# Normalised residual self-attention, eight-head stage then single-head stage, batch of eight

A Trainium2 kernel in raw Bass, and a series of changes to it. Each change is traced through the code, then its result is given.

After the eight-head stage, `one_head` runs a prologue and then a loop of eight trips, each with `BODY` = 16 steps, two halves (`u`) of eight row tiles. In step m the tensor engine forms scores two tiles ahead, transposes `probs[m % 2]` and accumulates products. The vector engine takes row maxima and reciprocals and writes the `LO` rests of the transposes, the scalar engine takes exponentials, divides and makes the `HI` copies, and gpsimd splits the projections of the next half into high and low parts. One PSUM tensor, `misc`, serves the average, the projections and the output in turn, at fixed `(tile, place)` slots of the tensor engine's loop. Counting semaphores alone order the engines and the DMAs, and each trip subtracts what it consumed.

## The inputs

The reference program's inputs, by name, type and shape:

~~~text
x: float32 [8, 128, 32, 32]
L0_conv_gn_w: float32 [128]
L0_conv_gn_b: float32 [128]
L0_conv_qkv_w: float32 [384, 128]
L0_conv_qkv_b: float32 [384]
L0_conv_proj_w: float32 [128, 128]
L0_conv_proj_b: float32 [128]
L1_conv_gamma: float32 [128]
L1_conv_beta: float32 [128]
L1_conv_w_qkv: float32 [384, 128]
L1_conv_b_qkv: float32 [384]
L1_conv_w_proj: float32 [128, 128]
L1_conv_b_proj: float32 [128]
L2_conv_gn_gamma: float32 [128]
L2_conv_gn_beta: float32 [128]
L2_conv_wq: float32 [128, 128]
L2_conv_bq: float32 [128]
L2_conv_wk: float32 [128, 128]
L2_conv_bk: float32 [128]
L2_conv_wv: float32 [128, 128]
L2_conv_bv: float32 [128]
L2_conv_wp: float32 [128, 128]
L2_conv_bp: float32 [128]
L3_conv_gamma: float32 [128]
L3_conv_beta: float32 [128]
L3_conv_wq: float32 [128, 128]
L3_conv_bq: float32 [128]
L3_conv_wk: float32 [128, 128]
L3_conv_bk: float32 [128]
L3_conv_wv: float32 [128, 128]
L3_conv_bv: float32 [128]
L3_conv_wo: float32 [128, 128]
L3_conv_bo: float32 [128]
~~~

## The kernel

This version passes the check below. Parts that the changes do not touch are left out, as marked.

~~~python
from contextlib import ExitStack
import concourse.bass as bass
from concourse import mybir
ALU = mybir.AluOpType
ACT = mybir.ActivationFunctionType
AX = mybir.AxisListType
F32 = mybir.dt.float32
BF16 = mybir.dt.bfloat16
F32R = mybir.dt.float32r
P = 128
T = 1024
B = 8
HALF = 512
TILES = T // P
GROUP = 4
HEADS = 8
CH = P // HEADS
QUAD = 4
TERMS = 6
KS = TERMS * CH
KM = KS + 3
W_Q, W_K, W_V, W_GAMMA, W_BETA, W_BQ, W_BK = 0, P, 2 * P, 3 * P, 3 * P + 1, 3 * P + 2, 3 * P + 3
NG = 3 * P + 4
W_P, W_BP = NG, NG + P
NO = P + 1
# ... lines 26 to 38 left out
class Own:
    def __init__(self, eng, sem):
        self.eng, self.sem, self.n = eng, sem, 0
    def mark(self, instruction):
        instruction.then_inc(self.sem, 1)
        self.n += 1
    def wait(self):
        self.eng.wait_ge(self.sem, self.n)
    def done(self, instruction):
        self.mark(instruction)
        self.wait()
    def drain(self):
        self.eng.sem_inc(self.sem, -self.n)
        self.n = 0
def many_heads(nc, ctx0, x, w, bv, out):
    EPS = 1e-5
    GROUPS = 2 * TILES
    UNITS = QUAD * TILES
    MH = UNITS // 2
    AVG, MAX1, K0, K1, Q0, Q1, V0, V1, MAX0, O0, O1 = 0, 1, 3, 4, 5, 6, 8, 9, 12, 14, 15
    PAIRS = 2 * B // 2
    CONSTS = 13
    ctx = ExitStack()
    with ctx:
        def sb(name, shape, dt=F32):
            return ctx.enter_context(nc.sbuf_tensor("h_" + name, shape, dt))
        def psum(name, shape):
            return ctx.enter_context(nc.psum_tensor("h_" + name, shape, F32))
        def sem(name):
            return ctx0.enter_context(nc.semaphore("h_" + name))
# ... lines 69 to 72 left out
        den_dram = nc.dram_tensor("den_dram", (HEADS, T), F32).ap()
        rden_dram = nc.dram_tensor("rden_dram", (HEADS, T), F32).ap()
# ... lines 75 to 142 left out
        def _(sp):
            def load_g(row, layer):
                sp.dma_start(x_in[:, :], row).then_inc(load_dma, 16)
                sp.dma_start(wg[:, :], w[layer, :, 0:NG]).then_inc(load_dma, 16)
                sp.dma_start(bvb[:, :], bv[layer, :, :].to_broadcast([P, P])).then_inc(load_dma, 16)
            def replicate(par, u):
                sp.wait_ge(parts_ready, 2 * u + 1)
# ... lines 150 to 160 left out
            def gather(quad):
                sp.dma_start(den_dram[quad * QUAD:(quad + 1) * QUAD, :], av[quad][CH:P:32, :]).then_inc(av_dma, 16)
                for j in range(QUAD):
                    to = (quad * QUAD + j) * CH
                    sp.dma_start(num[to:to + CH, :], av[quad][32 * j:32 * j + CH, :]).then_inc(av_dma, 16)
# ... lines 166 to 193 left out
            def spread():
                sp.dma_start(rden_dram.rearrange("h (p t) -> (h p) t", p=CH), rden[:, :]).then_inc(den_dma, 16)
                sp.wait_ge(den_dma, 16)
                sp.dma_start(rrep[:, :], rden_dram.rearrange("h (a t) -> h a t", a=1).to_broadcast([HEADS, CH, T])).then_inc(den_dma, 16)
                sp.wait_ge(load_dma, 16)
                sp.sem_inc(load_dma, -16)
                sp.wait_ge(den_dma, 32)
                sp.sem_inc(den_dma, -32)
                sp.sem_inc(o_in, 1)
# ... lines 203 to 233 left out
        def _(pool):
# ... lines 235 to 247 left out
            def split(n, which):
                pool.wait_ge(evacuated, n)
                tt, whole, (lead, middle, last) = nc.gpsimd.tensor_tensor, full[which][:, :], (parts[which][:, p, :] for p in range(3))
                own.done(tt(middle, whole, lead, ALU.subtract))
                own.done(tt(rest[:, :], whole, lead, ALU.subtract))
                own.done(tt(last, rest[:, :], middle, ALU.subtract))
                pool.sem_inc(parts_ready, 1)
            def stage_g(u):
                pool.wait_ge(coef_ready, u + 1)
                tt = nc.gpsimd.tensor_tensor
                own.done(tt(co[:, 4:5], co[:, 1:2], exponent[:, :], ALU.pow))
                own.done(tt(co[:, 2:3], co[:, 4:5], wg[:, W_GAMMA:W_GAMMA + 1], ALU.mult))
                own.done(tt(co[:, 5:6], gs[:, 0:1], co[:, 2:3], ALU.mult))
                tt(co[:, 3:4], wg[:, W_BETA:W_BETA + 1], co[:, 5:6], ALU.subtract).then_inc(scale_ready, 1)
                split(2 * u + 1, "k")
                split(2 * u + 2, "q")
            def normalise(n):
                pool.wait_ge(o_in, n)
                nc.gpsimd.tensor_tensor(attn[:, :], num[:, :], rrep[:, :], ALU.mult).then_inc(attn_ready, 1)
            def split_max(n, th):
                pool.wait_ge(nmax_ready, n)
                new, to = nmax[:, th * MH:(th + 1) * MH], nparts[th]
                own.done(nc.gpsimd.tensor_scalar(to[:, 0, :], new, 1.0, None, ALU.mult))
                own.done(nc.gpsimd.tensor_tensor(nrest[:, :], new, to[:, 0, :], ALU.subtract))
                own.done(nc.gpsimd.tensor_scalar(to[:, 1, :], nrest[:, :], 1.0, None, ALU.mult))
                own.done(nc.gpsimd.tensor_tensor(to[:, 2, :], nrest[:, :], to[:, 1, :], ALU.subtract))
                pool.sem_inc(nparts_ready, 1)
# ... lines 275 to 296 left out
        def _(dve):
            own = Own(dve, dve_own)
            def statistics(n):
                dve.wait_ge(g_in, n)
                for c in range(2):
                    own.mark(nc.vector.bn_stats(bst[:, c, :], x_in[:, c * HALF:(c + 1) * HALF]))
                own.wait()
                own.done(nc.vector.bn_aggr(mv[:, :], bst[:, :, :]))
                own.mark(nc.vector.tensor_copy(st2[:, 0:1], mv[:, 0:1]))
                nc.vector.scalar_tensor_tensor(out=st2[:, 1:2], in0=mv[:, 0:1], scalar=mv[:, 0:1], in1=mv[:, 1:2],
                                               op0=ALU.mult, op1=ALU.add).then_inc(stats_ready, 1)
            def coefficients(n):
                dve.wait_ge(misc_for_dve, n)
                own.done(nc.vector.tensor_copy(gs[:, :], misc[:, 0:2]))
                dve.sem_inc(misc_dve, 1)
                own.done(nc.vector.scalar_tensor_tensor(out=co[:, 0:1], in0=gs[:, 0:1], scalar=gs[:, 0:1],
                                                        in1=gs[:, 1:2], op0=ALU.mult, op1=ALU.subtract))
                nc.vector.tensor_scalar(co[:, 1:2], co[:, 0:1], -1.0, EPS, ALU.mult, ALU.add).then_inc(coef_ready, 1)
            def values(n, par, c, last=None):
                dve.wait_ge(misc_for_dve, n)
                nc.vector.tensor_tensor(
                    vT[par][:, 4 * c:4 * c + 4, :, 0:CH],
                    misc[:, :].rearrange("p (s h c) -> p s h c", s=4, h=HEADS),
                    bvb[:, :].rearrange("p (a h c) -> p a h c", a=1, h=HEADS).to_broadcast([P, 4, HEADS, CH]),
                    ALU.add).then_inc(misc_dve, 1)
            def invert(n):
                dve.wait_ge(den_ready, n)
                nc.vector.reciprocal(rden[:, :], den[:, :]).then_inc(rden_ready, 1)
            def output(n, c):
                dve.wait_ge(misc_for_dve, n)
                own.done(nc.vector.scalar_tensor_tensor(
                    out=y[:, c * HALF:(c + 1) * HALF], in0=misc[:, :], scalar=wo[:, P:P + 1],
                    in1=x_res[:, c * HALF:(c + 1) * HALF], op0=ALU.add, op1=ALU.add))
                if c == 0:
                    dve.sem_inc(misc_dve, 1)
                dve.sem_inc(y_ready, 1)
            def maximum(n, unit):
                dve.wait_ge(scores_ready, n + 1)
                reduce = nc.vector.tensor_reduce(nmax[:, unit:unit + 1], s_ps[n % 2][:, :, :], AX.XY, ALU.max, negate=True)
                if unit % MH != MH - 1:
                    reduce.then_inc(max_done, 1)
                else:
                    own.done(reduce)
                    dve.sem_inc(max_done, 1)
                    dve.sem_inc(nmax_ready, 1)
# ... lines 342 to 387 left out
        def _(act):
            own = Own(act, act_own)
            def evacuate(n, which, c, hold=False):
                act.wait_ge(misc_for_act, n)
                bias = wg[:, W_BQ:W_BQ + 1] if which == "q" else wg[:, W_BK:W_BK + 1]
                cols = slice(c * HALF, (c + 1) * HALF)
                own.mark(nc.scalar.activation(full[which][:, cols], misc[:, :], ACT.Identity, bias=bias))
            def leading(which, c):
                cols = slice(c * HALF, (c + 1) * HALF)
                own.mark(nc.scalar.copy(parts[which][:, 0, cols], full[which][:, cols]))
            def normalise(c):
                cols = slice(c * HALF, (c + 1) * HALF)
                nc.scalar.activation(h[:, cols], x_in[:, cols], ACT.Identity, bias=co[:, 3:4],
                                     scale=co[:, 2:3]).then_inc(h_ready, 1)
            def max_rows(n, th):
                act.wait_ge(misc_for_act, n)
                own.mark(nc.scalar.copy(mrow[th][:, :], misc_bf[0:3 * MH, 0:P]))
            def send_max_rows(step, th):
                own.wait()
                act.sem_inc(misc_act, 1)
                par, quad = step // 2 % 2, step % 2
                act.dma_start(qrep[par][KS:KM, th, quad * QUAD:(quad + 1) * QUAD, :],
                              mrow[th][:, :]).then_inc(mrow_dma, 16)
            def sums(n, quad, th):
                act.wait_ge(pv_done, n + 2)
                own.mark(nc.scalar.copy(av[quad][:, th * HALF:(th + 1) * HALF], pv_ps[:, :]))
# ... lines 414 to 431 left out
            with act.Fori(0, PAIRS):
                for s in range(4):
# ... lines 434 to 436 left out
                    for k in range(GROUPS):
                        g = GROUPS * s + k
                        act.wait_ge(pv_done, g + 1)
                        for j in range(QUAD):
                            n = QUAD * g + j
                            act.wait_ge(st_ready, n + 1)
                            nc.scalar.activation(probs[g % 2][:, j, :], st_ps[j % 2][:, :], ACT.Exp,
                                                 scale=1.0 / CH ** 0.5).then_inc(exp_done, 1)
                            if j == 0 and k - 1 in order:
                                if k - 1 == MAX1:
# ... lines 447 to 488 left out
        def _(pe):
            def project(c, column, ready):
                nc.tensor.matmul(misc[:, :], wg[:, column:column + P], h[:, c * HALF:(c + 1) * HALF],
                                 start=True, stop=True).then_inc(ready, 1)
            def project_values(c):
                for n in range(4):
                    t = 4 * c + n
                    last = nc.tensor.matmul(misc[:, n * P:(n + 1) * P], h[:, t * P:(t + 1) * P],
                                            wg[:, W_V:W_V + P], start=True, stop=True)
                last.then_inc(misc_for_dve, 1)
            def project_output(c):
                nc.tensor.matmul(misc[:, :], wo[:, 0:P], attn[:, c * HALF:(c + 1) * HALF],
                                 start=True, stop=True).then_inc(misc_for_dve, 1)
            def average():
                nc.tensor.matmul(misc[:, 0:2], gmat[:, :], st2[:, :], start=True, stop=True).then_inc(misc_for_dve, 1)
            def transpose_max(th):
                nc.tensor.transpose(misc_bf[0:3 * MH, 0:P], nparts[th][:, :, :].rearrange("p a b -> p (a b)"),
                                    ident[:, :]).then_inc(misc_for_act, 1)
            def row_scores(n, par, quad, unit, halves=(0, 1)):
                th, head, tile = unit // MH, quad * QUAD + unit % MH // (TILES // 2), unit % (TILES // 2)
                for c in halves:
                    last = nc.tensor.matmul(s_ps[n % 2][:, c, :], qrep[par][0:KS, th, head, tile * P:(tile + 1) * P],
                                            krep[par][0:KS, head, c * HALF:(c + 1) * HALF], start=True, stop=True)
                if 1 in halves:
                    last.then_inc(scores_ready, 1)
# ... lines 514 to 516 left out
            average()
            pe.wait_ge(misc_dve, 1)
            pe.wait_ge(h_ready, 2)
            project(0, W_K, misc_for_act)
# ... lines 521 to 527 left out
            project_values(0)
            pe.wait_ge(misc_dve, 2)
            project_values(1)
            pe.wait_ge(misc_dve, 3)
            pe.wait_ge(rep_ready, 1)
            for unit in range(UNITS):
# ... lines 534 to 545 left out
            with pe.Fori(0, PAIRS):
                for s in range(4):
# ... lines 548 to 553 left out
                    def products(k):
                        g = GROUPS * s + k
                        pe.wait_ge(exp_done, QUAD * (g + 1))
                        if k % TILES == 0:
                            pe.wait_ge(pv_free, 2 * s + k // TILES + 1)
                        for j in range(QUAD):
                            last = nc.tensor.matmul(pv_ps[32 * j:32 * j + 32, :],
                                                    vT[par][:, k % TILES, quad * QUAD + j, :], probs[g % 2][:, j, :],
                                                    start=(k % TILES == 0), stop=(k % TILES == TILES - 1))
                        last.then_inc(pv_done, 1)
                    def in_shared_bank(k):
                        if k == MAX1:
                            if quad == 0:
                                pe.wait_ge(misc_dve, d + 1)
                            pe.wait_ge(nparts_ready, 2 * s + 1)
                            transpose_max(1)
                        elif k == MAX0:
                            if quad == 0:
                                pe.wait_ge(misc_dve, d + 3)
                            else:
                                pe.wait_ge(misc_act, a + 8)
# ... lines 575 to 598 left out
                        elif k == V1:
                            pe.wait_ge(misc_dve, d + 2)
                            project_values(1)
                        elif k == O0:
# ... lines 603 to 605 left out
                        elif k == O1:
                            pe.wait_ge(misc_dve, d + 4)
                            project_output(1)
                    def m_unit(unit, half):
                        if half == 0:
                            pe.wait_ge(max_done, UNITS * s + unit + 1)
                        row_scores(unit, mpar, mquad, unit, (half,))
# ... lines 613 to 642 left out
                pe.sem_inc(misc_act, -16)
                pe.sem_inc(misc_dve, -8)
                pe.sem_inc(h_ready, -4)
                pe.sem_inc(nparts_ready, -8)
                pe.sem_inc(attn_ready, -2)
            pe.wait_ge(mrow_dma, 16)
            pe.wait_ge(misc_act, 1)
            pe.wait_ge(attn_ready, 1)
            project_output(0)
            pe.wait_ge(misc_dve, 1)
            project_output(1)
def one_head(nc, ctx0, w, bv, out):
    EPS = 1e-6
    SCALE = float(P) ** -0.5
    HT = TILES // 2
    PAIRS = 2 * B // 2
    BODY = 2 * TILES
    AVG, O0, K0, K1, Q0, V0, O1, Q1, V1 = (0, 1), (1, 0), (1, 2), (2, 2), (3, 2), (4, 1), (5, 1), (6, 2), (7, 1)
    HI, LO = 0, 1
    ctx = ExitStack()
    with ctx:
        def sb(name, shape, dt=F32):
            return ctx.enter_context(nc.sbuf_tensor("o_" + name, shape, dt))
        def psum(name, shape):
            return ctx.enter_context(nc.psum_tensor("o_" + name, shape, F32))
        def sem(name):
            return ctx0.enter_context(nc.semaphore("o_" + name))
        q = [sb(f"q{i}", [P, 2, T], F32R) for i in range(2)]
        k = [sb(f"k{i}", [P, 2, T], F32R) for i in range(2)]
        vT = [sb(f"vT{i}", [P, 2, TILES, P], F32R) for i in range(2)]
        full = {"q": sb("qf", [P, T]), "k": sb("kf", [P, T]), "v": sb("vf", [P, T])}
        probs = [sb(f"probs{i}", [P, T]) for i in range(2)]
        pT = [sb(f"pT{i}", [P, 2, TILES, HALF], F32R) for i in range(2)]
        x_in = sb("x_in", [P, T])
        x_res = sb("x_res", [P, T])
        wg = [sb(f"wg{i}", [P, NG]) for i in range(2)]
        bvb = [sb(f"bvb{i}", [P, P]) for i in range(2)]
        wo = sb("wo", [P, NO])
        h = sb("h", [P, T])
# ... lines 682 to 693 left out
        bias = sb("bias", [P, 2])
        rsum = sb("rsum", [P, 2])
        rinv = sb("rinv", [P, 2])
        s_ps = [psum(f"s{i}", [P, 2, HALF]) for i in range(2)]
        t_ps = [psum(f"t{i}", [P, HT, P]) for i in range(2)]
        pv_ps = psum("pv", [P, HALF])
        misc = psum("misc", [P, HALF])
        consts = sem("consts")
        CONSTS = 10
        zeros = sem("zeros")
        s_ready = sem("s_ready")
        bias_ready = sem("bias_ready")
        exp_ready = sem("exp_ready")
        rinv_ready = sem("rinv_ready")
        p_ready = sem("p_ready")
        t_ready = sem("t_ready")
        hi_ready = sem("hi_ready")
        t_free = sem("t_free")
        pv_ready = sem("pv_ready")
        attn_ready = sem("attn_ready")
        misc_act = sem("misc_act")
        misc_dve = sem("misc_dve")
        misc_for_act = sem("misc_for_act")
        misc_for_dve = sem("misc_for_dve")
        kq_full = sem("kq_full")
        v_full = sem("v_full")
        kq_parts = sem("kq_parts")
        v_parts = sem("v_parts")
        stats_ready = sem("stats_ready")
        coef_ready = sem("coef_ready")
        scale_ready = sem("scale_ready")
        h_ready = sem("h_ready")
        x_dma = sem("x_dma")
        w_dma = [sem(f"w_dma{i}") for i in range(2)]
        o_dma = sem("o_dma")
        x_used = sem("x_used")
        w_used = sem("w_used")
        y_ready = sem("y_ready")
        act_own, dve_own, pool_own = sem("act_own"), sem("dve_own"), sem("pool_own")
        block = ctx.enter_context(nc.Block())
        @block.sync
        def _(sp):
            def load_weights(par, layer):
                sp.dma_start(wg[par][:, :], w[layer, :, 0:NG]).then_inc(w_dma[par], 16)
                sp.dma_start(bvb[par][:, :], bv[layer, :, :].to_broadcast([P, P])).then_inc(w_dma[par], 16)
            sp.dma_start(x_in[:, :], out[0, :, :]).then_inc(x_dma, 16)
            load_weights(0, 2)
            load_weights(1, 2)
            sp.dma_start(x_res[:, :], out[B - 1, :, :]).then_inc(o_dma, 48)
            sp.wait_ge(x_used, 1)
            sp.sem_inc(x_used, -1)
            sp.dma_start(x_in[:, :], out[1, :, :]).then_inc(x_dma, 16)
            with sp.Fori(0, PAIRS) as pair:
                for u in range(2):
                    i = 2 * pair + u
                    sp.wait_ge(w_used, u + 1)
                    load_weights(u, ((i + 2) // B + 2) % 4)
                    sp.wait_ge(x_used, u + 1)
                    sp.dma_start(x_in[:, :], out[(i + 2) % B, :, :]).then_inc(x_dma, 16)
                    sp.wait_ge(y_ready, 2 * (u + 1))
                    sp.dma_start(out[(i + B - 1) % B, :, :], y[:, :]).then_inc(o_dma, 16)
                    sp.dma_start(x_res[:, :], out[i % B, :, :]).then_inc(o_dma, 16)
                    sp.dma_start(wo[:, :], w[i // B + 2, :, W_P:W_P + NO]).then_inc(o_dma, 16)
                sp.sem_inc(w_used, -2)
                sp.sem_inc(x_used, -2)
                sp.sem_inc(y_ready, -4)
            sp.wait_ge(y_ready, 2)
            sp.dma_start(out[B - 1, :, :], y[:, :]).then_inc(o_dma, 16)
            sp.wait_ge(o_dma, 16)
        @block.gpsimd
        def _(pool):
            own = Own(pool, pool_own)
            set_up_constants(nc, pool, gmat, ident_bf, consts)
            n = 5
            for part, value in ((exponent[:, :], -0.5), (wo[:, :], 0.0), (attn[:, :], 0.0), (vT[1][:, :, :, :].bitcast(F32), 0.0)):
                pool.wait_ge(consts, n)
                nc.gpsimd.memset(part, value).then_inc(consts, 1)
                n += 1
            pool.wait_ge(consts, n)
            nc.gpsimd.tensor_scalar(ident[:, :], ident_bf[:, :], 1.0, None, ALU.mult).then_inc(consts, 1)
            def coefficients(n, par):
                pool.wait_ge(w_dma[par], 32)
                pool.wait_ge(coef_ready, n)
                tt = nc.gpsimd.tensor_tensor
                own.done(tt(co[:, 4:5], co[:, 1:2], exponent[:, :], ALU.pow))
                own.done(tt(co[:, 2:3], co[:, 4:5], wg[par][:, W_GAMMA:W_GAMMA + 1], ALU.mult))
                own.done(tt(co[:, 5:6], gs[:, 0:1], co[:, 2:3], ALU.mult))
                tt(co[:, 3:4], wg[par][:, W_BETA:W_BETA + 1], co[:, 5:6], ALU.subtract).then_inc(scale_ready, 1)
            def split(source, hi, lo, ready):
                own.done(nc.gpsimd.tensor_copy(hi, source))
                nc.gpsimd.tensor_tensor(lo, source, hi.bitcast(F32), ALU.subtract).then_inc(ready, 1)
            def split_kq(n, operand, name, c):
                pool.wait_ge(kq_full, n)
                cols = slice(c * HALF, (c + 1) * HALF)
                split(full[name][:, cols], operand[:, HI, cols], operand[:, LO, cols], kq_parts)
            def split_v(n, par, c):
                pool.wait_ge(v_full, n)
                tiles = slice(c * HT, (c + 1) * HT)
                split(full["v"][:, c * HALF:(c + 1) * HALF].rearrange("p (s c) -> p s c", s=HT),
                      vT[par][:, HI, tiles, :], vT[par][:, LO, tiles, :], v_parts)
            def stage_g(u, par):
                coefficients(u + 1, par)
                split_kq(4 * u + 1, k[par], "k", 0)
                split_kq(4 * u + 2, k[par], "k", 1)
                split_kq(4 * u + 3, q[par], "q", 0)
                split_v(2 * u + 1, par, 0)
                split_kq(4 * u + 4, q[par], "q", 1)
                split_v(2 * u + 2, par, 1)
            stage_g(0, 0)
            pool.sem_inc(w_dma[0], -32)
            pool.sem_inc(coef_ready, -1)
            pool.sem_inc(kq_full, -4)
            pool.sem_inc(v_full, -2)
            own.drain()
            with pool.Fori(0, PAIRS):
                stage_g(0, 1)
                stage_g(1, 0)
                pool.sem_inc(w_dma[0], -32)
                pool.sem_inc(w_dma[1], -32)
                pool.sem_inc(coef_ready, -2)
                pool.sem_inc(kq_full, -8)
                pool.sem_inc(v_full, -4)
                own.drain()
        @block.vector
        def _(dve):
            own = Own(dve, dve_own)
            def statistics(n):
                dve.wait_ge(x_dma, 16 * n)
                for c in range(2):
                    own.mark(nc.vector.bn_stats(bst[:, c, :], x_in[:, c * HALF:(c + 1) * HALF]))
                own.wait()
                own.done(nc.vector.bn_aggr(mv[:, :], bst[:, :, :]))
                own.done(nc.vector.tensor_copy(st2[:, 0:1], mv[:, 0:1]))
                nc.vector.scalar_tensor_tensor(out=st2[:, 1:2], in0=mv[:, 0:1], scalar=mv[:, 0:1], in1=mv[:, 1:2],
                                               op0=ALU.mult, op1=ALU.add).then_inc(stats_ready, 1)
            def coefficients(n):
                dve.wait_ge(misc_for_dve, n)
                own.done(nc.vector.tensor_copy(gs[:, :], misc[:, 0:2]))
                dve.sem_inc(misc_dve, 1)
                own.done(nc.vector.scalar_tensor_tensor(out=co[:, 0:1], in0=gs[:, 0:1], scalar=gs[:, 0:1],
                                                        in1=gs[:, 1:2], op0=ALU.mult, op1=ALU.subtract))
                nc.vector.tensor_scalar(co[:, 1:2], co[:, 0:1], -1.0, EPS, ALU.mult, ALU.add).then_inc(coef_ready, 1)
            def values(n, par, c):
                dve.wait_ge(misc_for_dve, n)
                own.done(nc.vector.tensor_tensor(
                    full["v"][:, c * HALF:(c + 1) * HALF].rearrange("p (s c) -> p s c", s=HT),
                    misc[:, :].rearrange("p (s c) -> p s c", s=HT),
                    bvb[par][:, :].rearrange("p (a c) -> p a c", a=1).to_broadcast([P, HT, P]), ALU.add))
                dve.sem_inc(misc_dve, 1)
                dve.sem_inc(v_full, 1)
                if c == 1:
                    dve.sem_inc(w_used, 1)
            def output(n, c):
                dve.wait_ge(misc_for_dve, n)
                own.done(nc.vector.scalar_tensor_tensor(
                    out=y[:, c * HALF:(c + 1) * HALF], in0=misc[:, :], scalar=wo[:, P:P + 1],
                    in1=x_res[:, c * HALF:(c + 1) * HALF], op0=ALU.add, op1=ALU.add))
                dve.sem_inc(misc_dve, 1)
                dve.sem_inc(y_ready, 1)
            def maximum(n, tile):
                dve.wait_ge(s_ready, n)
                b = tile % 2
                own.done(nc.vector.tensor_reduce(nmax[:, b:b + 1], s_ps[b][:, :, :], AX.XY, ALU.max, negate=True))
                nc.vector.tensor_scalar(bias[:, b:b + 1], nmax[:, b:b + 1], SCALE, None, ALU.mult).then_inc(bias_ready, 1)
            def invert(n, tile):
                dve.wait_ge(exp_ready, n)
                b = tile % 2
                nc.vector.reciprocal(rinv[:, b:b + 1], rsum[:, b:b + 1]).then_inc(rinv_ready, 1)
            def rests(m):
                for bank in range(2):
                    dve.wait_ge(hi_ready, 2 * m + bank + 1)
                    to = (slice(None), slice(bank * HT, (bank + 1) * HT), slice(m % HT * P, (m % HT + 1) * P))
                    pt = pT[m // HT % 2]
                    nc.vector.tensor_tensor(pt[:, LO, :, :][to], t_ps[bank][:, :, :],
                                            pt[:, HI, :, :][to].bitcast(F32), ALU.subtract).then_inc(t_free, 1)
            nc.vector.memset(pT[1][:, HI, :, :].bitcast(F32), 0.0).then_inc(zeros, 1)
            nc.vector.memset(pT[1][:, LO, :, :].bitcast(F32), 0.0).then_inc(zeros, 1)
            statistics(1)
            coefficients(1)
            maximum(1, 0)
            invert(1, 0)
            maximum(2, 1)
            invert(2, 1)
            values(2, 0, 0)
            values(3, 0, 1)
            statistics(2)
            dve.sem_inc(x_dma, -32)
            dve.sem_inc(misc_for_dve, -3)
            dve.sem_inc(s_ready, -2)
            dve.sem_inc(exp_ready, -2)
            own.drain()
            with dve.Fori(0, PAIRS):
                for m in range(BODY):
                    u, tile = m // TILES, m % TILES
                    base = 5 * u
                    maximum(m + 1, m + 2)
                    if tile == AVG[0]:
                        coefficients(base + 1)
                    if tile == O0[0]:
                        output(base + 2, 0)
                    rests(m)
                    if tile == V0[0]:
                        values(base + 3, 1 - u, 0)
                    if tile == O1[0]:
                        output(base + 4, 1)
                    if tile == V1[0]:
                        values(base + 5, 1 - u, 1)
                    invert(m + 1, m + 2)
                    if tile == HT - 1:
                        statistics(u + 1)
                dve.sem_inc(x_dma, -32)
                dve.sem_inc(misc_for_dve, -10)
                dve.sem_inc(s_ready, -BODY)
                dve.sem_inc(exp_ready, -BODY)
                dve.sem_inc(hi_ready, -2 * BODY)
                own.drain()
            output(1, 0)
            output(2, 1)
        @block.scalar
        def _(act):
            own = Own(act, act_own)
            def normalise(c):
                cols = slice(c * HALF, (c + 1) * HALF)
                own.mark(nc.scalar.activation(h[:, cols], x_in[:, cols], ACT.Identity, bias=co[:, 3:4],
                                              scale=co[:, 2:3]))
            def normalised():
                normalise(0)
                normalise(1)
                own.wait()
                act.sem_inc(h_ready, 1)
                act.sem_inc(x_used, 1)
            def evacuate(n, name, c, par):
                act.wait_ge(misc_for_act, n)
                column = W_BK if name == "k" else W_BQ
                own.done(nc.scalar.activation(full[name][:, c * HALF:(c + 1) * HALF], misc[:, :], ACT.Identity,
                                              bias=wg[par][:, column:column + 1]))
                act.sem_inc(misc_act, 1)
                act.sem_inc(kq_full, 1)
            def exponentials(n, tile):
                act.wait_ge(bias_ready, n)
                b = tile % 2
                nc.scalar.activation(probs[b][:, :], s_ps[b][:, :, :], ACT.Exp, bias=bias[:, b:b + 1], scale=SCALE,
                                     accum_out=rsum[:, b:b + 1]).then_inc(exp_ready, 1)
            def divide(n, tile):
                act.wait_ge(rinv_ready, n)
                b = tile % 2
                nc.scalar.activation(probs[b][:, :], probs[b][:, :], ACT.Copy, scale=rinv[:, b:b + 1]).then_inc(p_ready, 1)
            def products(n, c):
                act.wait_ge(pv_ready, n)
                nc.scalar.copy(attn[:, c * HALF:(c + 1) * HALF], pv_ps[:, :]).then_inc(attn_ready, 1)
            act.wait_ge(scale_ready, 1)
            act.sem_inc(scale_ready, -1)
            normalised()
            evacuate(1, "k", 0, 0)
            evacuate(2, "k", 1, 0)
            evacuate(3, "q", 0, 0)
            evacuate(4, "q", 1, 0)
            act.sem_inc(misc_for_act, -4)
            exponentials(1, 0)
            divide(1, 0)
            exponentials(2, 1)
            act.sem_inc(bias_ready, -2)
            act.sem_inc(rinv_ready, -1)
            act.wait_ge(consts, CONSTS)
            own.drain()
            with act.Fori(0, PAIRS):
                for m in range(BODY):
                    u, tile = m // TILES, m % TILES
                    base = 4 * u
                    if tile % HT == 0:
                        products(m // HT + 1, 0 if tile < HT else 1)
                    if tile == K0[0] + 1:
                        evacuate(base + 1, "k", 0, 1 - u)
                    if tile == K1[0] + 1:
                        evacuate(base + 2, "k", 1, 1 - u)
                    if tile == Q0[0] + 1:
                        evacuate(base + 3, "q", 0, 1 - u)
                    if tile == Q1[0] + 1:
                        evacuate(base + 4, "q", 1, 1 - u)
                    divide(m + 1, m + 1)
                    for bank in range(2):
                        act.wait_ge(t_ready, 2 * m + bank + 1)
                        nc.scalar.copy(pT[m // HT % 2][:, HI, bank * HT:(bank + 1) * HT, m % HT * P:(m % HT + 1) * P],
                                       t_ps[bank][:, :, :]).then_inc(hi_ready, 1)
                    exponentials(m + 1, m + 2)
                    if tile == AVG[0]:
                        act.wait_ge(scale_ready, u + 1)
                        normalised()
                act.sem_inc(bias_ready, -BODY)
                act.sem_inc(rinv_ready, -BODY)
                act.sem_inc(misc_for_act, -8)
                act.sem_inc(pv_ready, -4)
                act.sem_inc(t_ready, -2 * BODY)
                act.sem_inc(scale_ready, -2)
                own.drain()
            products(1, 0)
            products(2, 1)
        @block.tensor
        def _(pe):
            def project(par, c, column):
                nc.tensor.matmul(misc[:, :], wg[par][:, column:column + P], h[:, c * HALF:(c + 1) * HALF],
                                 start=True, stop=True).then_inc(misc_for_act, 1)
            def project_values(par, c):
                for n in range(4):
                    t = 4 * c + n
                    last = nc.tensor.matmul(misc[:, n * P:(n + 1) * P], h[:, t * P:(t + 1) * P],
                                            wg[par][:, W_V:W_V + P], start=True, stop=True)
                last.then_inc(misc_for_dve, 1)
            def project_output(c):
                nc.tensor.matmul(misc[:, :], wo[:, 0:P], attn[:, c * HALF:(c + 1) * HALF],
                                 start=True, stop=True).then_inc(misc_for_dve, 1)
            def average():
                nc.tensor.matmul(misc[:, 0:2], gmat[:, :], st2[:, :], start=True, stop=True).then_inc(misc_for_dve, 1)
            def split_product(to, stationary, moving, start=True, stop=True):
                pairs = ((HI, HI), (HI, LO), (LO, HI))
                for n, (a, b) in enumerate(pairs):
                    last = nc.tensor.matmul(to, stationary(a), moving(b), start=start and n == 0,
                                            stop=stop and n == len(pairs) - 1)
                return last
            def scores(par, n):
                tile = n % TILES
                for c in range(2):
                    last = split_product(s_ps[n % 2][:, c, :],
                                         lambda part: q[par][:, part, tile * P:(tile + 1) * P],
                                         lambda part: k[par][:, part, c * HALF:(c + 1) * HALF])
                last.then_inc(s_ready, 1)
            def products(half, quarter):
                for st in (2 * quarter, 2 * quarter + 1):
                    last = split_product(pv_ps[:, :], lambda part: vT[half // 2 % 2][:, part, st, :],
                                         lambda part: pT[half % 2][:, part, st, :],
                                         start=(st == 0), stop=(st == TILES - 1))
                if quarter == 3:
                    last.then_inc(pv_ready, 1)
# ... lines 1027 to 1030 left out
            average()
            pe.wait_ge(misc_dve, 1)
            pe.wait_ge(h_ready, 1)
            project(0, 0, W_K)
# ... lines 1035 to 1048 left out
            project_values(0, 0)
            pe.wait_ge(misc_dve, 2)
            project_values(0, 1)
            pe.sem_inc(kq_parts, -3)
# ... lines 1053 to 1056 left out
            with pe.Fori(0, PAIRS):
                for m in range(BODY):
                    u, tile = m // TILES, m % TILES
                    a, d = 4 * u, 5 * u
                    def in_shared_bank(slot):
                        if slot == AVG:
                            pe.wait_ge(misc_dve, d + 1)
                            pe.wait_ge(stats_ready, u + 1)
                            average()
                        elif slot == O0:
                            pe.wait_ge(misc_dve, d + 2)
                            pe.wait_ge(o_dma, 48 * (u + 1))
                            pe.wait_ge(attn_ready, 2 * u + 1)
                            project_output(0)
                        elif slot == K0:
                            pe.wait_ge(misc_dve, d + 3)
                            pe.wait_ge(h_ready, u + 1)
                            project(1 - u, 0, W_K)
                        elif slot == K1:
                            pe.wait_ge(misc_act, a + 1)
                            project(1 - u, 1, W_K)
                        elif slot == Q0:
                            pe.wait_ge(misc_act, a + 2)
                            project(1 - u, 0, W_Q)
                        elif slot == V0:
                            pe.wait_ge(misc_act, a + 3)
                            project_values(1 - u, 0)
                        elif slot == O1:
                            pe.wait_ge(misc_dve, d + 4)
                            project_output(1)
                        elif slot == Q1:
                            pe.wait_ge(misc_dve, d + 5)
                            project(1 - u, 1, W_Q)
                        elif slot == V1:
                            pe.wait_ge(misc_act, a + 4)
                            project_values(1 - u, 1)
                    pe.wait_ge(p_ready, m + 1)
                    if tile == 2:
                        pe.wait_ge(kq_parts, a + 1)
                    if tile == TILES - 2:
                        pe.wait_ge(kq_parts, a + 4)
                    scores((m + 2) // TILES % 2, m + 2)
                    in_shared_bank((tile, 0))
                    for bank in range(2):
                        pe.wait_ge(t_free, 2 * m + bank + 1)
                        for n in range(HT):
                            st = bank * HT + n
                            last = nc.tensor.transpose(t_ps[bank][:, n, :], probs[m % 2][:, st * P:(st + 1) * P], ident[:, :])
                        last.then_inc(t_ready, 1)
                    in_shared_bank((tile, 1))
                    if m % HT == 0:
                        pe.wait_ge(attn_ready, m // HT + 1)
                    if tile == HT:
                        pe.wait_ge(v_parts, 2 * (u + 1))
                    products((m // HT + 3) % 4, m % HT)
                    in_shared_bank((tile, 2))
                pe.sem_inc(t_free, -2 * BODY)
                pe.sem_inc(attn_ready, -4)
                pe.sem_inc(o_dma, -96)
                pe.sem_inc(p_ready, -BODY)
                pe.sem_inc(kq_parts, -8)
                pe.sem_inc(v_parts, -4)
# ... lines 1119 to 1124 left out
            for quarter in range(4):
                products(3, quarter)
            pe.wait_ge(misc_dve, 1)
            pe.wait_ge(o_dma, 48)
            pe.sem_inc(o_dma, -48)
            project_output(0)
            pe.wait_ge(misc_dve, 2)
            pe.wait_ge(attn_ready, 2)
            project_output(1)
def layout(inputs):
    import numpy as np
    def column(a):
        return np.asarray(a).reshape(P, 1)
# ... lines 1138 to 1159 left out
    return np.stack(stack), np.stack(rows)
def program(nc, x, w, bv, out):
    with ExitStack() as ctx:
        many_heads(nc, ctx, x, w, bv, out)
        one_head(nc, ctx, w, bv, out)
def kernel(**inputs):
# ... lines 1166 to 1172 left out
    args = [nc.dram_tensor(name, a.shape, F32, kind="ExternalInput").ap() for name, a in arrays.items()]
    out = nc.dram_tensor("out_dram", (B, P, T), F32, kind="ExternalOutput").ap()
# ... lines 1175 to 1178 left out
~~~

## The check

Each version is built for the chip and then run in the instruction-level simulator with its race detector on. The run must end, and the outputs must be finite and agree with the reference within bounds. A version can fail by a data race (a PSUM bank conflict among them), a semaphore race, a deadlock, NaN or inf, wrong values, a read of memory that it has not written, or a refusal by the build. The simulator fills memory that was never written with NaN and refuses most reads of bytes that still belong to an earlier tile.

## Change 1, to the kernel above

~~~diff
--- before.py
+++ after.py
@@ -704,7 +704,6 @@
         s_ready = sem("s_ready")
         bias_ready = sem("bias_ready")
         exp_ready = sem("exp_ready")
-        rinv_ready = sem("rinv_ready")
         p_ready = sem("p_ready")
         t_ready = sem("t_ready")
         hi_ready = sem("hi_ready")
@@ -796,8 +795,8 @@
                 split_kq(4 * u + 1, k[par], "k", 0)
                 split_kq(4 * u + 2, k[par], "k", 1)
                 split_kq(4 * u + 3, q[par], "q", 0)
+                split_kq(4 * u + 4, q[par], "q", 1)
                 split_v(2 * u + 1, par, 0)
-                split_kq(4 * u + 4, q[par], "q", 1)
                 split_v(2 * u + 2, par, 1)
             stage_g(0, 0)
             pool.sem_inc(w_dma[0], -32)
@@ -855,10 +854,12 @@
                 b = tile % 2
                 own.done(nc.vector.tensor_reduce(nmax[:, b:b + 1], s_ps[b][:, :, :], AX.XY, ALU.max, negate=True))
                 nc.vector.tensor_scalar(bias[:, b:b + 1], nmax[:, b:b + 1], SCALE, None, ALU.mult).then_inc(bias_ready, 1)
-            def invert(n, tile):
+            def divide(n, tile):
                 dve.wait_ge(exp_ready, n)
                 b = tile % 2
-                nc.vector.reciprocal(rinv[:, b:b + 1], rsum[:, b:b + 1]).then_inc(rinv_ready, 1)
+                own.done(nc.vector.reciprocal(rinv[:, b:b + 1], rsum[:, b:b + 1]))
+                nc.vector.tensor_scalar(probs[b][:, :], probs[b][:, :], rinv[:, b:b + 1], None,
+                                        ALU.mult).then_inc(p_ready, 1)
             def rests(m):
                 for bank in range(2):
                     dve.wait_ge(hi_ready, 2 * m + bank + 1)
@@ -871,9 +872,9 @@
             statistics(1)
             coefficients(1)
             maximum(1, 0)
-            invert(1, 0)
+            divide(1, 0)
             maximum(2, 1)
-            invert(2, 1)
+            divide(2, 1)
             values(2, 0, 0)
             values(3, 0, 1)
             statistics(2)
@@ -889,17 +890,17 @@
                     maximum(m + 1, m + 2)
                     if tile == AVG[0]:
                         coefficients(base + 1)
+                    rests(m)
                     if tile == O0[0]:
                         output(base + 2, 0)
-                    rests(m)
+                    if tile == O1[0]:
+                        output(base + 3, 1)
                     if tile == V0[0]:
-                        values(base + 3, 1 - u, 0)
-                    if tile == O1[0]:
-                        output(base + 4, 1)
+                        values(base + 4, 1 - u, 0)
                     if tile == V1[0]:
                         values(base + 5, 1 - u, 1)
-                    invert(m + 1, m + 2)
-                    if tile == HT - 1:
+                    divide(m + 1, m + 2)
+                    if tile == HT:
                         statistics(u + 1)
                 dve.sem_inc(x_dma, -32)
                 dve.sem_inc(misc_for_dve, -10)
@@ -934,10 +935,6 @@
                 b = tile % 2
                 nc.scalar.activation(probs[b][:, :], s_ps[b][:, :, :], ACT.Exp, bias=bias[:, b:b + 1], scale=SCALE,
                                      accum_out=rsum[:, b:b + 1]).then_inc(exp_ready, 1)
-            def divide(n, tile):
-                act.wait_ge(rinv_ready, n)
-                b = tile % 2
-                nc.scalar.activation(probs[b][:, :], probs[b][:, :], ACT.Copy, scale=rinv[:, b:b + 1]).then_inc(p_ready, 1)
             def products(n, c):
                 act.wait_ge(pv_ready, n)
                 nc.scalar.copy(attn[:, c * HALF:(c + 1) * HALF], pv_ps[:, :]).then_inc(attn_ready, 1)
@@ -950,10 +947,8 @@
             evacuate(4, "q", 1, 0)
             act.sem_inc(misc_for_act, -4)
             exponentials(1, 0)
-            divide(1, 0)
             exponentials(2, 1)
             act.sem_inc(bias_ready, -2)
-            act.sem_inc(rinv_ready, -1)
             act.wait_ge(consts, CONSTS)
             own.drain()
             with act.Fori(0, PAIRS):
@@ -970,7 +965,6 @@
                         evacuate(base + 3, "q", 0, 1 - u)
                     if tile == Q1[0] + 1:
                         evacuate(base + 4, "q", 1, 1 - u)
-                    divide(m + 1, m + 1)
                     for bank in range(2):
                         act.wait_ge(t_ready, 2 * m + bank + 1)
                         nc.scalar.copy(pT[m // HT % 2][:, HI, bank * HT:(bank + 1) * HT, m % HT * P:(m % HT + 1) * P],
@@ -980,7 +974,6 @@
                         act.wait_ge(scale_ready, u + 1)
                         normalised()
                 act.sem_inc(bias_ready, -BODY)
-                act.sem_inc(rinv_ready, -BODY)
                 act.sem_inc(misc_for_act, -8)
                 act.sem_inc(pv_ready, -4)
                 act.sem_inc(t_ready, -2 * BODY)
@@ -1078,17 +1071,17 @@
                         elif slot == Q0:
                             pe.wait_ge(misc_act, a + 2)
                             project(1 - u, 0, W_Q)
+                        elif slot == Q1:
+                            pe.wait_ge(misc_act, a + 3)
+                            project(1 - u, 1, W_Q)
+                        elif slot == O1:
+                            pe.wait_ge(misc_act, a + 4)
+                            project_output(1)
                         elif slot == V0:
-                            pe.wait_ge(misc_act, a + 3)
+                            pe.wait_ge(misc_dve, d + 4)
                             project_values(1 - u, 0)
-                        elif slot == O1:
-                            pe.wait_ge(misc_dve, d + 4)
-                            project_output(1)
-                        elif slot == Q1:
+                        elif slot == V1:
                             pe.wait_ge(misc_dve, d + 5)
-                            project(1 - u, 1, W_Q)
-                        elif slot == V1:
-                            pe.wait_ge(misc_act, a + 4)
                             project_values(1 - u, 1)
                     pe.wait_ge(p_ready, m + 1)
                     if tile == 2:
~~~

The per-row division of `probs` moves from the scalar to the vector engine, `rinv_ready` goes, and the waits and counts for `Q1`, `O1`, `V0` and `V1`, `split_v`'s place and `statistics` are reordered. Two things are to be checked: whether each `misc_dve` and `misc_act` count awaited is reached under the slot order printed, and whether `probs[b]` is scaled before its transposes and overwritten only afterwards.

At the start of a half `misc_dve` holds the `d + 1` that `AVG` awaits; `coefficients` makes it `d + 2` and `output(base + 2, 0)` makes it `d + 3`. The slot tuple is unchanged, so the tensor engine meets `V0` at `(4, 1)`, ahead of `O1` at `(5, 1)` and `Q1` at `(6, 2)`, and there asks `pe.wait_ge(misc_dve, d + 4)`. The vector engine's tile 4 stands at `values(base + 4, 1 - u, 0)`, which for `u` = 0 needs `misc_for_dve` at 4; `AVG` and `O0` raised it to 2. Each waits for the other. `O1` hides a second fault, since its `misc_act` `a + 4` needs the later `Q1`, but `V0` is met first.

For `probs[b]`, the scalar engine awaits `t_ready` before `exponentials` overwrites it, `divide` awaits `exp_ready`, and `p_ready` follows the scaling. This place holds.

The tensor engine stops with `t_ready` at 10, so the scalar engine stops awaiting 11. `Q1` is unissued, `kq_full` stays 3, and the fourth `split_kq`, now ahead of `split_v`, awaits 4. No engine can move.

Verdict: it deadlocks.

Result: the version deadlocked.

~~~text
DeadlockException: Deadlock detected!
simulate(): machine quiescent with 37 timeline(s) still parked — deadlock:
  core 0 I-3488: parked on SemWait { wait: SyncWait { sync_type: semaphore, id: 154, ant_name: Some("o_kq_full"), wait_mode: sem_ge_imm, wait_value: Some(4), wait_reg: None }, receive_overhead_ns: 35 }
  core 0 I-3490: parked on DeviceAcquire { device: Engine { engine: Pool, component: WAIT_STAGE }, role: OTHER, parts: DeviceParts { mask: 65535, mode: 0 } }
  core 0 I-3492: parked on DeviceAcquire { device: Engine { engine: Pool, component: WAIT_STAGE }, role: OTHER, parts: DeviceParts { mask: 65535, mode: 0 } }
  core 0 I-3494: parked on DeviceAcquire { device: Engine { engine: Pool, component: WAIT_STAGE }, role: OTHER, parts: DeviceParts { mask: 65535, mode: 0 } }
[cut]
~~~

## Change 2, to the kernel above

~~~diff
--- before.py
+++ after.py
@@ -657,7 +657,7 @@
     HT = TILES // 2
     PAIRS = 2 * B // 2
     BODY = 2 * TILES
-    AVG, O0, K0, K1, Q0, V0, O1, Q1, V1 = (0, 1), (1, 0), (1, 2), (2, 2), (3, 2), (4, 1), (5, 1), (6, 2), (7, 1)
+    AVG, O0, K0, K1, Q0, V0, O1, Q1, V1 = (0, 1), (0, 2), (1, 2), (2, 2), (3, 2), (4, 1), (5, 1), (6, 2), (7, 1)
     HI, LO = 0, 1
     ctx = ExitStack()
     with ctx:
@@ -704,7 +704,6 @@
         s_ready = sem("s_ready")
         bias_ready = sem("bias_ready")
         exp_ready = sem("exp_ready")
-        rinv_ready = sem("rinv_ready")
         p_ready = sem("p_ready")
         t_ready = sem("t_ready")
         hi_ready = sem("hi_ready")
@@ -855,10 +854,12 @@
                 b = tile % 2
                 own.done(nc.vector.tensor_reduce(nmax[:, b:b + 1], s_ps[b][:, :, :], AX.XY, ALU.max, negate=True))
                 nc.vector.tensor_scalar(bias[:, b:b + 1], nmax[:, b:b + 1], SCALE, None, ALU.mult).then_inc(bias_ready, 1)
-            def invert(n, tile):
+            def divide(n, tile):
                 dve.wait_ge(exp_ready, n)
                 b = tile % 2
-                nc.vector.reciprocal(rinv[:, b:b + 1], rsum[:, b:b + 1]).then_inc(rinv_ready, 1)
+                own.done(nc.vector.reciprocal(rinv[:, b:b + 1], rsum[:, b:b + 1]))
+                nc.vector.tensor_scalar(probs[b][:, :], probs[b][:, :], rinv[:, b:b + 1], None,
+                                        ALU.mult).then_inc(p_ready, 1)
             def rests(m):
                 for bank in range(2):
                     dve.wait_ge(hi_ready, 2 * m + bank + 1)
@@ -871,9 +872,9 @@
             statistics(1)
             coefficients(1)
             maximum(1, 0)
-            invert(1, 0)
+            divide(1, 0)
             maximum(2, 1)
-            invert(2, 1)
+            divide(2, 1)
             values(2, 0, 0)
             values(3, 0, 1)
             statistics(2)
@@ -889,16 +890,16 @@
                     maximum(m + 1, m + 2)
                     if tile == AVG[0]:
                         coefficients(base + 1)
+                    rests(m)
                     if tile == O0[0]:
                         output(base + 2, 0)
-                    rests(m)
                     if tile == V0[0]:
                         values(base + 3, 1 - u, 0)
                     if tile == O1[0]:
                         output(base + 4, 1)
                     if tile == V1[0]:
                         values(base + 5, 1 - u, 1)
-                    invert(m + 1, m + 2)
+                    divide(m + 1, m + 2)
                     if tile == HT - 1:
                         statistics(u + 1)
                 dve.sem_inc(x_dma, -32)
@@ -934,10 +935,6 @@
                 b = tile % 2
                 nc.scalar.activation(probs[b][:, :], s_ps[b][:, :, :], ACT.Exp, bias=bias[:, b:b + 1], scale=SCALE,
                                      accum_out=rsum[:, b:b + 1]).then_inc(exp_ready, 1)
-            def divide(n, tile):
-                act.wait_ge(rinv_ready, n)
-                b = tile % 2
-                nc.scalar.activation(probs[b][:, :], probs[b][:, :], ACT.Copy, scale=rinv[:, b:b + 1]).then_inc(p_ready, 1)
             def products(n, c):
                 act.wait_ge(pv_ready, n)
                 nc.scalar.copy(attn[:, c * HALF:(c + 1) * HALF], pv_ps[:, :]).then_inc(attn_ready, 1)
@@ -950,10 +947,8 @@
             evacuate(4, "q", 1, 0)
             act.sem_inc(misc_for_act, -4)
             exponentials(1, 0)
-            divide(1, 0)
             exponentials(2, 1)
             act.sem_inc(bias_ready, -2)
-            act.sem_inc(rinv_ready, -1)
             act.wait_ge(consts, CONSTS)
             own.drain()
             with act.Fori(0, PAIRS):
@@ -970,7 +965,6 @@
                         evacuate(base + 3, "q", 0, 1 - u)
                     if tile == Q1[0] + 1:
                         evacuate(base + 4, "q", 1, 1 - u)
-                    divide(m + 1, m + 1)
                     for bank in range(2):
                         act.wait_ge(t_ready, 2 * m + bank + 1)
                         nc.scalar.copy(pT[m // HT % 2][:, HI, bank * HT:(bank + 1) * HT, m % HT * P:(m % HT + 1) * P],
@@ -980,7 +974,6 @@
                         act.wait_ge(scale_ready, u + 1)
                         normalised()
                 act.sem_inc(bias_ready, -BODY)
-                act.sem_inc(rinv_ready, -BODY)
                 act.sem_inc(misc_for_act, -8)
                 act.sem_inc(pv_ready, -4)
                 act.sem_inc(t_ready, -2 * BODY)
~~~

The division of `probs` moves from the scalar to the vector engine without `rinv_ready`, and `O0` moves to slot `(0, 2)` with its `output` after `rests(m)`. Two things are to be checked: whether `p_ready` and `t_ready` order `exponentials`, `divide` and the transposes on `probs[b]`, and whether the new `O0` place meets its waits on `misc_dve`, `o_dma` and `attn_ready` without a cycle.

The vector prologue calls `divide` twice, so `p_ready` is 2 before the loop, and step m lifts it to m + 3; a trip adds 16 and the tensor engine removes `BODY`. `pe.wait_ge(p_ready, m + 1)` therefore passes only once tile m is scaled. Inside `divide`, `exp_ready` puts the scaling after the exponential, and `own.done` holds the multiply until `rinv` is written. `exponentials(m + 1, m + 2)` overwrites `probs[m % 2]` after the scalar engine has awaited `t_ready` 2m + 2. By the Trainium skill's page "TensorE: Matmul & The Clock Gate" matmuls finish in program order, so the increment on `last` covers a bank's four transposes.

`O0` at `(0, 2)` awaits `misc_dve` `d + 2`, which `coefficients` gives ahead of `rests(m)`. Its `attn_ready` `2 * u + 1` equals the `m // HT + 1` just awaited at m = 0 and m = 8. `o_dma` has 48 from the first `x_res` load, and 48 more after the previous half's two outputs. `rests` frees the transpose banks before `output` waits, and `K0` is the first slot to need `d + 3`, so no cycle forms.

Verdict: it passes the check.

Result: the version passed the check.

## Change 3, on top of change 2

~~~diff
--- before.py
+++ after.py
@@ -657,7 +657,7 @@
     HT = TILES // 2
     PAIRS = 2 * B // 2
     BODY = 2 * TILES
-    AVG, O0, K0, K1, Q0, V0, O1, Q1, V1 = (0, 1), (0, 2), (1, 2), (2, 2), (3, 2), (4, 1), (5, 1), (6, 2), (7, 1)
+    AVG, O0, K0, K1, Q0, V0, O1, Q1, V1 = (0, 1), (1, 0), (1, 2), (2, 2), (3, 2), (4, 1), (5, 1), (6, 2), (7, 1)
     HI, LO = 0, 1
     ctx = ExitStack()
     with ctx:
@@ -704,6 +704,7 @@
         s_ready = sem("s_ready")
         bias_ready = sem("bias_ready")
         exp_ready = sem("exp_ready")
+        rinv_ready = sem("rinv_ready")
         p_ready = sem("p_ready")
         t_ready = sem("t_ready")
         hi_ready = sem("hi_ready")
@@ -890,9 +891,9 @@
                     maximum(m + 1, m + 2)
                     if tile == AVG[0]:
                         coefficients(base + 1)
-                    rests(m)
                     if tile == O0[0]:
                         output(base + 2, 0)
+                    rests(m)
                     if tile == V0[0]:
                         values(base + 3, 1 - u, 0)
                     if tile == O1[0]:
~~~

`O0` returns to slot `(1, 0)`, its `output` goes back ahead of `rests(m)`, and `rinv_ready` is allocated again while `divide` stays on the vector engine. Two things are to be checked: whether `output(base + 2, 0)` can finish before `rests(m)` without the tensor engine waiting on that `rests`, and whether no engine's progress depends on `rinv_ready`.

In tile 1 the tensor engine issues `scores`, then `O0` at `(1, 0)`, then the transposes. `O0` needs `misc_dve` `d + 2` from the `coefficients` of tile 0, `attn_ready` `2 * u + 1`, already awaited in tile 0, and `o_dma` `48 * (u + 1)`, from DMAs issued before this half's outputs. On the vector engine `maximum(m + 1, m + 2)` takes scores issued ahead of `O0`, then `output(base + 2, 0)` awaits `misc_for_dve` at `base + 2`, which `O0` raises.

For `u` = 0, tile 0's transposes ask `t_free` 1 and 2 before `rests(0)` can run, so the loop opens with 2, and `rests(0)` lifts it to 4. Tile 1's transposes ask 3 and 4; only tile 2 asks 5 and 6, which need `rests(1)`. `output` therefore finishes without that `rests`, and `K0` at `(1, 2)` finds `d + 3`.

`rinv_ready = sem("rinv_ready")` is the name's only use. In the version it starts from, `one_head` has neither `invert` nor a scalar `divide`; the vector `divide` orders `rinv` through `dve_own` and hands over through `p_ready`. The count stays 0 and no engine awaits it.

Verdict: it passes the check.

Result: the version passed the check.
